# Routed-expert tile loop: table entries read in batches into registers, one joined weight buffer, and a thinner set of waits

A Trainium2 kernel in raw Bass, reviewed for correctness before it was run.

## The reference

~~~python
import numpy as np
import jax
import jax.numpy as jnp
def _softmax(x, axis=-1):
    return jax.nn.softmax(x, axis=axis)
def _gelu(x):
    return jax.nn.gelu(x, approximate=True)
def _silu(x):
    return jax.nn.silu(x)
def _sigmoid(x):
    return jax.nn.sigmoid(x)
def _layernorm(x, axis=-1, eps=1e-05):
    m = jnp.mean(x, axis=axis, keepdims=True)
    v = jnp.var(x, axis=axis, keepdims=True)
    return (x - m) / jnp.sqrt(v + eps)
def _scatter_add(tgt, idx, src, axis=0):
    return tgt.at[idx].add(src)
def _segment_sum(src, seg, n):
    return jax.ops.segment_sum(src, seg, n)
kernel_name = 'mk_adj_ffn_d1_adj_r2_f8a32e'
def setup_inputs(seed: int=0):
    np.random.seed(seed)
    _w = jnp.asarray
    def _rec_inputs():
        import jax
        import jax.numpy as jnp
        _gk = jax.random.key(seed)
        x = -0.0005207 + 1.001 * jax.random.normal(jax.random.fold_in(_gk, 1), (2048, 128), jnp.float32)
        _a = jax.random.bernoulli(jax.random.fold_in(_gk, 2), 0.00390625, (2048, 2048))
        _a = jnp.logical_or(_a, jnp.swapaxes(_a, -1, -2))
        _a = jnp.logical_or(_a, jnp.eye(2048, dtype=bool))
        _af = _a.astype(jnp.float32)
        _af = _af * jax.random.uniform(jax.random.fold_in(_gk, 3), (2048, 2048), jnp.float32, 0.05, 1)
        adj = _af
        return (x, adj)
    x, adj = _rec_inputs()
    def _L0_gnn_setup():
        import jax, jax.numpy as jnp
        import numpy as np
        key = jax.random.key(seed)
        k1, k2, k3, k4 = jax.random.split(key, 4)
        N, F_in, F_out = (4096, 128, 128)
        x = jax.random.normal(k1, (N, F_in), dtype=jnp.float32)
        adj = jax.random.uniform(k2, (N, N), dtype=jnp.float32)
        lim = 1.0 / np.sqrt(F_in)
        W = jax.random.uniform(k3, (F_out, F_in), dtype=jnp.float32, minval=-lim, maxval=lim)
        b = jax.random.uniform(k4, (F_out,), dtype=jnp.float32, minval=-lim, maxval=lim)
        return {'x': x, 'adj': adj, 'W': W, 'b': b}
    _L0_gnn_all = _L0_gnn_setup()
    _L0_gnn_in = {k: v for k, v in _L0_gnn_all.items() if k in ('W', 'b')}
    del _L0_gnn_all
    def _L0_ffn_setup():
        import jax, jax.numpy as jnp
        import numpy as np
        D_MODEL = 128
        N_EXPERTS = 16
        HIDDEN = 256
        SCALE = 0.02
        key = jax.random.key(seed)
        ks = jax.random.split(key, 5)
        x = jax.random.normal(ks[0], (4, 4096, D_MODEL), dtype=jnp.float32)
        gate_w = jax.random.normal(ks[1], (D_MODEL, N_EXPERTS), dtype=jnp.float32) * SCALE
        gate_b = jnp.zeros((N_EXPERTS,), dtype=jnp.float32)
        w1 = jax.random.normal(ks[2], (N_EXPERTS, D_MODEL, HIDDEN), dtype=jnp.float32) * SCALE
        w2 = jax.random.normal(ks[3], (N_EXPERTS, D_MODEL, HIDDEN), dtype=jnp.float32) * SCALE
        w3 = jax.random.normal(ks[4], (N_EXPERTS, HIDDEN, D_MODEL), dtype=jnp.float32) * SCALE
        return {'x': x, 'gate_w': gate_w, 'gate_b': gate_b, 'w1': w1, 'w2': w2, 'w3': w3}
    _L0_ffn_all = _L0_ffn_setup()
    _L0_ffn_in = {k: v for k, v in _L0_ffn_all.items() if k in ('gate_w', 'gate_b', 'w1', 'w2', 'w3')}
    del _L0_ffn_all
    return {'x': x, 'adj': adj, 'L0_gnn_W': _L0_gnn_in['W'], 'L0_gnn_b': _L0_gnn_in['b'], 'L0_ffn_gate_w': _L0_ffn_in['gate_w'], 'L0_ffn_gate_b': _L0_ffn_in['gate_b'], 'L0_ffn_w1': _L0_ffn_in['w1'], 'L0_ffn_w2': _L0_ffn_in['w2'], 'L0_ffn_w3': _L0_ffn_in['w3']}
def reference(x, adj, L0_gnn_W, L0_gnn_b, L0_ffn_gate_w, L0_ffn_gate_b, L0_ffn_w1, L0_ffn_w2, L0_ffn_w3):
    import jax
    import jax.numpy as jnp
    def _L0_gnn_ref(x, adj, W, b):
        import jax, jax.numpy as jnp
        import numpy as np
        N = adj.shape[0]
        adj = adj + jnp.eye(N, dtype=adj.dtype)
        deg = adj.sum(axis=1)
        deg_inv_sqrt = deg ** (-0.5)
        deg_inv_sqrt = jnp.where(jnp.isinf(deg_inv_sqrt), 0.0, deg_inv_sqrt)
        adj_normalized = deg_inv_sqrt[:, None] * adj * deg_inv_sqrt[None, :]
        support = x @ W.T + b
        return adj_normalized @ support
    def _L0_ffn_ref(x, gate_w, gate_b, w1, w2, w3):
        import jax, jax.numpy as jnp
        import numpy as np
        D_MODEL = 128
        N_EXPERTS = 16
        HIDDEN = 256
        SCALE = 0.02
        n_experts = w1.shape[0]
        logits = jnp.einsum('bsd,de->bse', x, gate_w) + gate_b
        probs = jax.nn.softmax(logits, axis=-1)
        top_probs, top_idx = jax.lax.top_k(probs, 2)
        top_probs = top_probs / jnp.sum(top_probs, axis=-1, keepdims=True)
        dispatch = jnp.sum(jax.nn.one_hot(top_idx, n_experts, dtype=x.dtype) * top_probs[..., None], axis=-2)
        h1 = jnp.einsum('bsd,edh->bseh', x, w1)
        h2 = jnp.einsum('bsd,edh->bseh', x, w2)
        hidden = jax.nn.silu(h1) * h2
        expert_out = jnp.einsum('bseh,eho->bseo', hidden, w3)
        return jnp.einsum('bseo,bse->bso', expert_out, dispatch)
    x = x + _L0_gnn_ref(_layernorm(x, axis=-1), adj, L0_gnn_W, L0_gnn_b)
    x = x + _L0_ffn_ref(_layernorm(x, axis=-1)[None], L0_ffn_gate_w, L0_ffn_gate_b, L0_ffn_w1, L0_ffn_w2, L0_ffn_w3)[0]
    return x
_drawn_inputs = setup_inputs
def setup_inputs(seed=0):
    import zlib
    import numpy as np
    out = dict(_drawn_inputs(seed))
    spreads = {'L0_ffn_gate_b': (0.0, 0.8)}
    factors = {'L0_ffn_gate_w': 8.0, 'L0_ffn_w1': 8.0, 'L0_ffn_w2': 8.0, 'L0_ffn_w3': 8.0}
    for name, (base, spread) in spreads.items():
        noise = np.random.default_rng([zlib.crc32(name.encode()), seed]).standard_normal(out[name].shape)
        drawn = base * np.exp(spread * noise) if base else spread * noise
        out[name] = jnp.asarray(drawn.astype(out[name].dtype))
    for name, factor in factors.items():
        out[name] = (out[name] * factor).astype(out[name].dtype)
    return out
~~~

## The kernel before

This version passed the check below.

Parts that the change does not touch are left out, as marked.

~~~python
from contextlib import ExitStack
import numpy as np
import concourse.bass as bass
from concourse import mybir
F32 = mybir.dt.float32
BF16 = mybir.dt.bfloat16
I32 = mybir.dt.int32
U32 = mybir.dt.uint32
ALU = mybir.AluOpType
ACT = mybir.ActivationFunctionType
AX_X = mybir.AxisListType.X
P = 128
BANK = 512
EPS = 1e-5
def graph_moe(nc, x, adj, w_gnn, b_gnn, gate_w, gate_b, w1, w2, w3, out):
    N, D = x.shape
    E, _, HID = w1.shape
    NT = N // P
    TOPK = 2
    RING = 4
    EAGER = BANK // P
    NPAIR = NT // 2
    XG = BANK // D
    NXG = NT // XG
    BLOCKS = BANK // P
    GROUPS = NT // BLOCKS
    HALF = N // 2
    HC = HID // P
    REGION = P + N
    NULL_ROW = E * REGION
    SLOTS = TOPK * N
    NTILE = SLOTS // P + E - 1
    ROW = D + 2
    NTP = NTILE + 1
    assert D == P and HC == 2 and 2 * HID == BANK and NT % RING == 0 and EAGER == RING
    with ExitStack() as ctx:
        def sb(name, shape, dtype=F32):
            return ctx.enter_context(nc.sbuf_tensor(name, shape, dtype))
        def sem(name):
            return ctx.enter_context(nc.semaphore(name))
        x_sorted = nc.dram_tensor("x_sorted", [NULL_ROW + P, ROW], F32, kind="Internal").ap()
        y_tokens = nc.dram_tensor("y_tokens", [SLOTS, D], F32, kind="Internal").ap()
        adjT = sb("adjT", [P, NT * N])
        a_rows = sb("a_rows", [P, RING, N])
        folded = sb("folded", [P, 2, HALF])
# ... lines 46 to 59 left out
        region_row = sb("region_row", [1, E])
        region_col = sb("region_col", [NTP, E])
        tile_no = sb("tile_no", [NTP, 1])
        tile_row = sb("tile_row", [NTP, 1])
        dest = sb("dest", [P, NT, TOPK], I32)
        minus_half = sb("minus_half", [P, NT])
# ... lines 66 to 91 left out
        slot = sb("slot", [P, 2, TOPK, 2], U32)
        cnt = sb("cnt", [NTP, E])
        cnt_up = sb("cnt_up", [NTP, E], I32)
        tiles_i = sb("tiles_i", [NTP, E], I32)
        tiles_f = sb("tiles_f", [NTP, E])
        zeros_e = sb("zeros_e", [NTP, E])
        upto = sb("upto", [NTP, E])
        prior = sb("prior", [NTP, E])
        end_row = sb("end_row", [NTP, E])
        passed = sb("passed", [NTP, E])
        is_own = sb("is_own", [NTP, E])
        n_passed = sb("n_passed", [NTP, 1])
        live = sb("live", [NTP, 1])
        start_sum = sb("start_sum", [NTP, 1])
        table_col = sb("table_col", [NTP, 2])
        table = sb("table", [1, 2 * NTP], I32)
        meta = sb("meta", [P, RING, 2])
        y_dest = sb("y_dest", [P, RING, 1])
        w12_at, w3_at, z_at = 0, EAGER * N, 8 * N
        w12 = adjT[:, w12_at:w12_at + E * BANK]
        w3s = adjT[:, w3_at:w3_at + E * HID]
        z_buf = adjT[:, z_at:z_at + NT * TOPK * D].rearrange("p (i k d) -> p i k d", k=TOPK, d=D)
        late = a_rows[:].rearrange("p u n -> p (u n)")
        used = 0
        def over(shape, pattern=None, **sizes):
            nonlocal used
            n = int(np.prod(shape))
            part = late[:, used:used + n]
            used += n
            return part.rearrange(pattern, **sizes) if pattern else part
        acc_sb = over([2, 2, P], "p (c t n) -> p c t n", c=2, t=2)
        rows = over([2, 2, TOPK, ROW], "p (c t k n) -> p c t k n", c=2, t=2, k=TOPK)
        xT2 = over([2, 2, P], "p (c t n) -> p c t n", c=2, t=2)
        xg = over([RING, ROW], "p (u n) -> p u n", u=RING)
        xgT = over([2, P], "p (u n) -> p u n", u=2)
        sil = over([2, HID], "p (u n) -> p u n", u=2)
        hid = over([2, HID], "p (u n) -> p u n", u=2)
        hidT = over([2, HID], "p (u n) -> p u n", u=2)
        y_out = over([RING, D], "p (u n) -> p u n", u=RING)
        assert used <= RING * N
        bank = [ctx.enter_context(nc.psum_tensor(f"bank{i}", [P, BANK], F32)) for i in range(8)]
# ... lines 133 to 175 left out
        count_psum = sem("count_psum")
        tab_step = sem("tab_step")
        tab_psum = sem("tab_psum")
        table_ready = sem("table_ready")
        w_loaded = sem("w_loaded")
        xg_loaded = [sem(f"xg_loaded{i}") for i in range(RING)]
        xgT_psum = sem("xgT_psum")
        xgT_ready = sem("xgT_ready")
        meta_ready = sem("meta_ready")
        h_psum = sem("h_psum")
        sil_ready = sem("sil_ready")
        hid_ready = sem("hid_ready")
        hidT_psum = sem("hidT_psum")
        hidT_ready = sem("hidT_ready")
        y_psum = sem("y_psum")
        y_ready = sem("y_ready")
        y_sent = [sem(f"y_sent{i}") for i in range(RING)]
        z_loaded = [sem(f"z_loaded{i}") for i in range(RING)]
        z_sum = sem("z_sum")
        out_ready = sem("out_ready")
        out_sent = sem("out_sent")
        NCONST = 14
        LAG = 3
        FULL = NTILE - LAG
        assert FULL % RING == 0
        def steps(eng, step):
            head = LAG + RING
            for s in range(head):
                step(s, s % RING, s // RING, range(min(s, LAG) + 1))
            with eng.Fori(0, FULL // RING - 1) as r:
                for s in range(head, head + RING):
                    step(RING * r + s, s % RING, r + s // RING, range(LAG + 1))
            for s in range(NTILE, NTILE + LAG):
                step(s, s % RING, s // RING, range(s - NTILE + 1, LAG + 1))
        block = ctx.enter_context(nc.Block())
        @block.sync
        def _(sp):
            x_v = x.rearrange("(i p) d -> p i d", p=P)
            for g in range(NXG):
                part = slice(g * XG, (g + 1) * XG)
                sp.dma_start(x_mid[:, part], x_v[:, part]).then_inc(x_loaded[g], 16)
            def load_rows(k, u):
                sp.dma_start(a_rows[:, u, :], adj[bass.ds(k * P, P), :]).then_inc(a_loaded[u], 16)
            for u in range(RING):
                load_rows(u, u)
            with sp.Fori(0, NT // RING - 1) as r:
                for u in range(RING):
                    sp.wait_ge(transposed, (RING * r + u + 1) * GROUPS)
                    sp.wait_ge(fold_done, RING * r + u + 1)
                    load_rows(RING * r + u + RING, u)
            sp.wait_ge(consts, NCONST)
            for e in range(E + 1):
                sp.dma_start(x_sorted[e * REGION:e * REGION + P, :], pad[:]).then_inc(pads_sent, 16)
            sp.wait_ge(eager_done, 1)
            w12_v = w12.rearrange("p (e n) -> p e n", e=E)
            sp.dma_start(w12_v[:, :, 0:HID], w1.rearrange("e d h -> d e h")).then_inc(w_loaded, 16)
            sp.dma_start(w12_v[:, :, HID:BANK], w2.rearrange("e d h -> d e h")).then_inc(w_loaded, 16)
            sp.wait_ge(acc_done, 1)
            for c in range(HC):
                sp.dma_start(w3s.rearrange("p (e c d) -> p e c d", e=E, c=HC)[:, :, c, :],
                             w3[:, c * P:(c + 1) * P, :].rearrange("e h d -> h e d")).then_inc(w_loaded, 16)
            for i in range(2):
                sp.wait_ge(rows_sent[i], 16 * 2 * TOPK * NPAIR // 2)
            sp.wait_ge(pads_sent, 16 * (E + 1))
            sp.wait_ge(table_ready, 1)
            def load_tile(t, u):
                first = sp.value_load(table[0:1, bass.ds(t, 1)], min_val=0, max_val=NULL_ROW)
                sp.dma_start(xg[:, u, :], x_sorted[bass.ds(first, P), :]).then_inc(xg_loaded[u], 16)
            for t in range(RING):
                load_tile(t, t)
            rounds = NTILE // RING
            with sp.Fori(0, rounds - 1) as r:
                for u in range(RING):
                    sp.wait_ge(meta_ready, RING * r + u + 1)
                    load_tile(RING * r + u + RING, u)
            for t in range(RING * rounds, NTILE):
                sp.wait_ge(meta_ready, t - RING + 1)
                load_tile(t, t % RING)
            for u in range(RING):
                sp.wait_ge(y_sent[u], 16 * len(range(u, NTILE, RING)))
            z_dram = y_tokens.rearrange("(i p k) d -> p i (k d)", p=P, k=TOPK)
            for q in range(RING):
                part = slice(q * NT // RING, (q + 1) * NT // RING)
                sp.dma_start(z_buf[:, part].rearrange("p i k d -> p i (k d)"), z_dram[:, part]).then_inc(z_loaded[q], 16)
            out_v = out.rearrange("(i p) d -> p i d", p=P)
            for q in range(RING):
                part = slice(q * NT // RING, (q + 1) * NT // RING)
                sp.wait_ge(out_ready, q + 1)
                sp.dma_start(out_v[:, part], x_mid[:, part]).then_inc(out_sent, 16)
            sp.wait_ge(out_sent, 16 * RING)
        @block.gpsimd
        def _(pool):
            nc.gpsimd.memset(ident[:], 0.0).then_inc(fill, 1)
            nc.gpsimd.memset(before[:], 1.0).then_inc(fill, 1)
            nc.gpsimd.memset(pad[:], 0.0).then_inc(fill, 1)
            pool.wait_ge(fill, 3)
# ... lines 272 to 288 left out
            def x_root(g):
                pool.wait_ge(x_var_ready, g + 1)
                part = slice(g * XG, (g + 1) * XG)
                nc.gpsimd.tensor_tensor(x_rstd[:, part], x_var[:, part], minus_half[:, part],
                                        ALU.pow).then_inc(x_rstd_ready, 1)
            def fold(k, u, q, first=False):
                pool.wait_ge(a_loaded[u], 16 * (q + 1))
                if not first:
                    pool.wait_ge(row_step, 3 * (k - 1) - 2)
                nc.gpsimd.tensor_tensor(folded[:, u % 2, :], a_rows[:, u, 0:HALF], a_rows[:, u, HALF:N],
                                        ALU.add).then_inc(fold_done, 1)
            def take_root(k):
                pool.wait_ge(row_step, 3 * k + 3)
                nc.gpsimd.tensor_tensor(root[:, bass.ds(k, 1)], degree[:, bass.ds(k, 1)],
                                        minus_half[:, 0:1], ALU.pow).then_inc(root_ready, 1)
            pool.wait_ge(consts, 2)
            x_root(0)
            x_root(1)
            for k in range(RING):
                fold(k, k, 0, first=k < 2)
                if k == 0:
                    x_root(2)
# ... lines 311 to 321 left out
            def send_rows(c, u):
                pool.wait_ge(slot_ready, c + 1)
                pool.wait_ge(dest_ready, c + 1)
                for t in range(2):
                    for k in range(TOPK):
                        nc.gpsimd.indirect_dma_start(
                            x_sorted, bass.IndirectOffsetOnAxis(ap=slot[:, u, k, t:t + 1], axis=0),
                            rows[:, u, t, k, :], None).then_inc(rows_sent[u], 16)
            pair_root(0)
            for c in range(NPAIR):
                if c + 1 < NPAIR:
                    pair_root(c + 1)
                send_rows(c, c % 2)
            for t in range(NTILE):
                u = t % RING
                pool.wait_ge(y_ready, t + 1)
                nc.gpsimd.indirect_dma_start(
                    y_tokens, bass.IndirectOffsetOnAxis(ap=y_dest[:, u, :].bitcast(U32), axis=0),
                    y_out[:, u, :], None, bounds_check=SLOTS - 1, oob_is_err=False).then_inc(y_sent[u], 16)
        @block.tensor
        def _(pe):
            pe.wait_ge(consts, 3)
            pe.wait_ge(par_loaded, 16 * 4)
            nc.tensor.transpose(bank[4][:, 0:P], w_nat[:], ident[:])
            nc.tensor.matmul(bank[4][:, P:P + D], ones_row[:], b_row[:], start=True, stop=True).then_inc(wb_psum, 1)
            def support_transpose(g):
                pe.wait_ge(xn_ready, (g + 1) * XG)
                if g >= 2:
                    pe.wait_ge(xnt_ready, g - 1)
                for i in range(XG):
                    mm = nc.tensor.transpose(bank[5 + g % 2][:, i * P:(i + 1) * P], support[:, g * XG + i, :], ident[:])
                mm.then_inc(xnt_psum, 1)
            def support_product(g):
# ... lines 355 to 363 left out
            blocks = adjT[:].rearrange("p (i j n) -> p i j n", i=NT, j=NT)
            def transpose_rows(k, u, q, first=False):
                pe.wait_ge(a_loaded[u], 16 * (q + 1))
                for g in range(GROUPS):
                    if not first:
                        pe.wait_ge(copied, (k - 1) * GROUPS + g + 1)
                    for j in range(BLOCKS):
                        at = (g * BLOCKS + j) * P
                        mm = nc.tensor.transpose(bank[g][:, j * P:(j + 1) * P], a_rows[:, u, at:at + P], ident[:])
                    mm.then_inc(transposed, 1)
            def eager(j, u, start=False, stop=False):
                pe.wait_ge(scale_step, 3 * j + 2)
                mm = nc.tensor.matmul(bank[4][:], scaled_now[:, u, :], blocks[:, 0:EAGER, j, :],
                                      start=start, stop=stop)
                if stop:
                    mm.then_inc(eager_done, 1)
            def eager_at(j, u):
                pe.wait_ge(scale_step, 3 * j + 2)
                v = adjT[:, 0:EAGER * N].rearrange("p (i m) -> p i m", i=EAGER)
                nc.tensor.matmul(bank[4][:], scaled_now[:, u, :], v[:, :, bass.ds(j * P, P)],
                                 start=False, stop=False)
            support_transpose(0)
            for k in range(RING):
                transpose_rows(k, k, 0, first=k == 0)
                if k + 1 < NXG:
                    support_transpose(k + 1)
# ... lines 390 to 398 left out
            def gather(c, lo, hi):
# ... lines 400 to 402 left out
                for j in range(lo, hi):
                    mm = nc.tensor.matmul(acc[:, 0:2 * P], scaled[:, j, :], blocks[:, 2 * c:2 * c + 2, j, :],
                                          start=j == 0, stop=j == NT - 1)
                if hi == NT:
                    mm.then_inc(acc_done, 1)
            def back(c):
                pe.wait_ge(acc_copied, c + 1)
                for t in range(2):
                    mm = nc.tensor.transpose(bank[2][:, t * P:(t + 1) * P], acc_sb[:, c % 2, t, :], ident[:])
                mm.then_inc(back_psum, 1)
            def turn_rows(c):
                pe.wait_ge(rows_ready, c + 1)
                for t in range(2):
                    mm = nc.tensor.transpose(bank[3][:, t * P:(t + 1) * P], rows[:, c % 2, t, 0, 0:D], ident[:])
                mm.then_inc(rowsT_psum, 1)
            def logits(c):
                pe.wait_ge(rowsT_ready, c + 1)
                for t in range(2):
                    o = bank[5][:, t * E:(t + 1) * E]
                    nc.tensor.matmul(o, xT2[:, c % 2, t, :], gate_sb[:], start=True, stop=False)
                    mm = nc.tensor.matmul(o, ones_row[:], gate_b_row[:], start=False, stop=True)
                mm.then_inc(logits_psum, 1)
            def ranks(c):
# ... lines 426 to 428 left out
                for t in range(2):
                    o = bank[6][:, t * E:(t + 1) * E]
                    nc.tensor.matmul(o, ones_row[:], region_row[:], start=True, stop=False)
                    nc.tensor.matmul(o, ones[:], members[:, c % 2, :], start=False, stop=False)
                    if t:
                        nc.tensor.matmul(o, ones[:], member[:, c % 2, 0, :], start=False, stop=False)
                    mm = nc.tensor.matmul(o, before[:], member[:, c % 2, t, :], start=False, stop=True)
                mm.then_inc(rank_psum, 1)
            pe.wait_ge(scale_step, 3 * NT)
# ... lines 438 to 456 left out
                gather(c + 1, 7, 11)
                logits(c)
                gather(c + 1, 11, NT)
            back(NPAIR - 1)
            ranks(NPAIR - 2)
            turn_rows(NPAIR - 1)
            logits(NPAIR - 1)
            ranks(NPAIR - 1)
            pe.wait_ge(members_ready, 2 * NPAIR)
            nc.tensor.matmul(bank[4][0:NTP, 0:E], ones[:, 0:NTP], members[:, NPAIR % 2, :],
                             start=True, stop=True).then_inc(count_psum, 1)
            pe.wait_ge(tab_step, 14)
            for n in range(2):
                mm = nc.tensor.matmul(bank[7][0:1, n * NTP:(n + 1) * NTP], table_col[:, n:n + 1],
                                      ident[0:NTP, 0:NTP], start=True, stop=True)
            mm.then_inc(tab_psum, 1)
            pe.wait_ge(table_ready, 1)
            pe.wait_ge(w_loaded, 16 * 4)
            def step(s, u, q, stages):
                if 0 in stages:
                    pe.wait_ge(xg_loaded[u], 16 * (q + 1))
                    nc.tensor.transpose(bank[u % 2][:, 0:P], xg[:, u, 0:D], ident[:]).then_inc(xgT_psum, 1)
                if 1 in stages:
                    v = (u - 1) % 2
                    ex = pe.value_load(table[0:1, bass.ds(s - 1 + NTP, 1)], min_val=0, max_val=E - 1)
                    pe.wait_ge(xgT_ready, s)
                    nc.tensor.matmul(bank[2 + v][:], xgT[:, v, :], w12[:, bass.ds(ex * BANK, BANK)],
                                     start=True, stop=True).then_inc(h_psum, 1)
                if 2 in stages:
                    v = u % 2
                    pe.wait_ge(hid_ready, s - 1)
                    for c in range(HC):
                        mm = nc.tensor.transpose(bank[4 + v][:, c * P:(c + 1) * P], hid[:, v, c * P:(c + 1) * P],
                                                 ident[:])
                    mm.then_inc(hidT_psum, 1)
                if 3 in stages:
                    v = (u - 3) % 2
                    ex = pe.value_load(table[0:1, bass.ds(s - 3 + NTP, 1)], min_val=0, max_val=E - 1)
                    pe.wait_ge(hidT_ready, s - 2)
                    if not isinstance(s, int) or s >= 5:
                        pe.wait_ge(y_ready, s - 4)
                    for c in range(HC):
                        mm = nc.tensor.matmul(bank[6 + v][:, 0:D], hidT[:, v, c * P:(c + 1) * P],
                                              w3s[:, bass.ds(ex * HID + c * D, D)], start=c == 0, stop=c == HC - 1)
                    mm.then_inc(y_psum, 1)
            steps(pe, step)
        @block.scalar
        def _(act):
            act.dma_start(w_nat[:], w_gnn).then_inc(par_loaded, 16)
            act.dma_start(b_row[:], b_gnn.rearrange("(a n) -> a n", a=1)).then_inc(par_loaded, 16)
            act.dma_start(gate_sb[:], gate_w).then_inc(par_loaded, 16)
            act.dma_start(gate_b_row[:], gate_b.rearrange("(a n) -> a n", a=1)).then_inc(par_loaded, 16)
            act.wait_ge(wb_psum, 1)
            nc.scalar.copy(w_t[:], bank[4][:, 0:P]).then_inc(wb_ready, 1)
            nc.scalar.copy(b_all[:], bank[4][:, P:P + D]).then_inc(wb_ready, 1)
            def copy_xn(g):
                act.wait_ge(xnt_psum, g + 1)
                if g >= 2:
                    act.wait_ge(sup_psum, g - 1)
                nc.scalar.copy(xn_t[:, g % 2, :], bank[5 + g % 2][:]).then_inc(xnt_ready, 1)
            def copy_rows(k):
                for g in range(GROUPS):
                    act.wait_ge(transposed, k * GROUPS + g + 1)
                    nc.scalar.copy(adjT[:, bass.ds(k * N + g * BANK, BANK)], bank[g][:]).then_inc(copied, 1)
            copy_xn(0)
            for k in range(RING):
# ... lines 523 to 534 left out
                    act.wait_ge(acc_done, c - 1)
                    src = bank[c % 2][:, 0:2 * P]
                nc.scalar.copy(acc_sb[:, c % 2].rearrange("p t n -> p (t n)"), src).then_inc(acc_copied, 1)
            def route(c):
                if c >= 2:
                    act.wait_ge(rows_sent[c % 2], 16 * 2 * TOPK * (c // 2))
                nc.scalar.copy(rows[:, c % 2, :, :, D + 1].bitcast(I32), dest[:, 2 * c:2 * c + 2, :]).then_inc(dest_ready, 1)
                act.wait_ge(rowsT_psum, c + 1)
                nc.scalar.copy(xT2[:, c % 2].rearrange("p t n -> p (t n)"), bank[3][:, 0:2 * P]).then_inc(rowsT_ready, 1)
                act.wait_ge(gap_ready, c + 1)
                nc.scalar.activation(e_gap[:], gap[:], ACT.Exp).then_inc(e_ready, 1)
            act.wait_ge(consts, NCONST)
            copy_acc(0)
            copy_acc(1)
            for c in range(NPAIR):
                route(c)
                if c >= 1 and c + 1 < NPAIR:
                    copy_acc(c + 1)
            def step(s, u, q, stages):
                if 1 in stages:
                    v = (u - 1) % 2
                    act.wait_ge(h_psum, s)
                    nc.scalar.activation(sil[:, v, :], bank[2 + v][:, 0:HID], ACT.Silu).then_inc(sil_ready, 1)
                if 2 in stages:
                    v = u % 2
                    act.wait_ge(hidT_psum, s - 1)
                    nc.scalar.copy(hidT[:, v, :], bank[4 + v][:, 0:HID]).then_inc(hidT_ready, 1)
            steps(act, step)
        @block.vector
        def _(dve):
            def x_moments(g):
                at = 2 * XG * g
                dve.wait_ge(x_loaded[g], 16)
                for n in range(XG):
                    nc.vector.bn_stats(x_stats[:, g * XG + n, :], x_mid[:, g * XG + n, :]).then_inc(x_stat, 1)
                for n in range(XG):
                    dve.wait_ge(x_stat, at + n + 1)
                    nc.vector.bn_aggr(x_mv[:, g * XG + n, :], x_stats[:, g * XG + n, :]).then_inc(x_stat, 1)
                dve.wait_ge(x_stat, at + 2 * XG)
                part = slice(g * XG, (g + 1) * XG)
                nc.vector.tensor_scalar(x_var[:, part], x_mv[:, part, 1], EPS, None, ALU.add).then_inc(x_var_ready, 1)
            def normalise_x(g):
                dve.wait_ge(x_rstd_ready, g + 1)
                for i in range(g * XG, (g + 1) * XG):
                    nc.vector.tensor_scalar(support[:, i, :], x_mid[:, i, :], x_mv[:, i, 0:1], x_rstd[:, i:i + 1],
                                            ALU.subtract, ALU.mult).then_inc(xn_ready, 1)
            def add_b(g):
                dve.wait_ge(sup_psum, g + 1)
# ... lines 583 to 586 left out
            def sum_rows(k, u):
                dve.wait_ge(fold_done, k + 1)
                col = bass.ds(k, 1)
                nc.vector.tensor_reduce(row_sum[:, col], folded[:, u % 2, :], AX_X, ALU.add).then_inc(row_step, 1)
                dve.wait_ge(row_step, 3 * k + 1)
                nc.vector.tensor_scalar(no_degree[:, col], row_sum[:, col], -1.0, None, ALU.is_equal).then_inc(row_step, 1)
                dve.wait_ge(row_step, 3 * k + 2)
                nc.vector.scalar_tensor_tensor(out=degree[:, col], in0=row_sum[:, col], scalar=1.0,
                                               in1=no_degree[:, col], op0=ALU.add, op1=ALU.add).then_inc(row_step, 1)
            def scale_rows(k, u, first=False):
                col = bass.ds(k, 1)
                dve.wait_ge(root_ready, k + 1)
                if isinstance(k, int) and k < NXG:
                    dve.wait_ge(sup_ready, k + 1)
                nc.vector.tensor_tensor(dinv[:, col], root[:, col], no_degree[:, col], ALU.subtract).then_inc(scale_step, 1)
                dve.wait_ge(scale_step, 3 * k + 1)
                if not first:
                    dve.wait_ge(transposed, k * GROUPS + 1)
                nc.vector.tensor_scalar(scaled_now[:, u, :], support[:, bass.ds(k, 1), :].rearrange("p a d -> p (a d)"),
                                        dinv[:, col], None, ALU.mult).then_inc(scale_step, 1)
                dve.wait_ge(scale_step, 3 * k + 2)
                nc.vector.tensor_copy(scaled[:, bass.ds(k, 1), :].rearrange("p a d -> p (a d)"),
                                      scaled_now[:, u, :])
                nc.vector.scalar_tensor_tensor(
                    out=x_mid[:, bass.ds(k, 1), :].rearrange("p a d -> p (a d)"), in0=scaled_now[:, u, :],
                    scalar=dinv[:, col], in1=x_mid[:, bass.ds(k, 1), :].rearrange("p a d -> p (a d)"),
                    op0=ALU.mult, op1=ALU.add).then_inc(scale_step, 1)
            x_moments(0)
            x_moments(1)
# ... lines 616 to 619 left out
            for k in range(RING):
# ... lines 621 to 624 left out
                if k:
                    scale_rows(k - 1, k - 1, first=True)
            with dve.Fori(0, NT // RING - 1) as r:
                for u in range(RING):
# ... lines 629 to 632 left out
            def mix(c):
                dve.wait_ge(back_psum, c + 1)
                for t in range(2):
                    i = 2 * c + t
                    nc.vector.scalar_tensor_tensor(out=x_mid[:, i, :], in0=bank[2][:, t * P:(t + 1) * P],
                                                   scalar=dinv[:, i:i + 1], in1=x_mid[:, i, :],
                                                   op0=ALU.mult, op1=ALU.add).then_inc(mix_step, 1)
                for t in range(2):
                    dve.wait_ge(mix_step, 6 * c + 1 + t)
# ... lines 642 to 645 left out
                dve.wait_ge(mix_step, 6 * c + 6)
                nc.vector.tensor_scalar(var[:], mv[:, :, 1], EPS, None, ALU.add).then_inc(var_ready, 1)
            def fill_rows(c):
                dve.wait_ge(rstd_ready, c + 1)
                if c >= 2:
                    dve.wait_ge(rows_sent[c % 2], 16 * 2 * TOPK * (c // 2))
                for k in range(TOPK):
                    for t in range(2):
                        v = nc.vector.tensor_scalar(rows[:, c % 2, t, k, 0:D], x_mid[:, 2 * c + t, :], mv[:, t, 0:1],
                                                    rstd[:, t:t + 1], ALU.subtract, ALU.mult)
                    if k == 0:
                        v.then_inc(rows_ready, 1)
            def choose(c):
                at = 6 * c
                dve.wait_ge(logits_psum, c + 1)
                for t in range(2):
                    nc.vector.max(best[:, t, :], bank[5][:, t * E:(t + 1) * E]).then_inc(pick_step, 1)
                dve.wait_ge(pick_step, at + 2)
                nc.vector.tensor_tensor(gap[:], best[:, :, 1], best[:, :, 0], ALU.subtract).then_inc(gap_ready, 1)
                for t in range(2):
                    v = nc.vector.max_index(best_at[:, t, :], best[:, t, :], bank[5][:, t * E:(t + 1) * E])
                v.then_inc(pick_step, 1)
                dve.wait_ge(pick_step, at + 3)
                for k in range(TOPK):
                    v = nc.vector.tensor_tensor(chosen[:, k], iota_e[:].unsqueeze(1).to_broadcast([P, 2, E]),
                                                best_at[:, :, k:k + 1].to_broadcast([P, 2, E]), ALU.is_equal)
                v.then_inc(pick_step, 1)
                dve.wait_ge(pick_step, at + 4)
                nc.vector.tensor_tensor(member[:, c % 2], chosen[:, 0], chosen[:, 1], ALU.add).then_inc(member_ready, 1)
                dve.wait_ge(member_ready, c + 1)
# ... lines 676 to 680 left out
                dve.wait_ge(e_ready, c + 1)
                nc.vector.tensor_scalar(e_sum[:], e_gap[:], 1.0, None, ALU.add).then_inc(pick_step, 1)
                dve.wait_ge(pick_step, at + 5)
                nc.vector.reciprocal(rows[:, c % 2, :, 0, D], e_sum[:]).then_inc(pick_step, 1)
            def place(c):
                dve.wait_ge(pick_step, 6 * c + 6)
                nc.vector.tensor_tensor(rows[:, c % 2, :, 1, D], e_gap[:], rows[:, c % 2, :, 0, D], ALU.mult)
                dve.wait_ge(rank_psum, c + 1)
                for k in range(TOPK):
                    v = nc.vector.tensor_tensor(picked[:, k], chosen[:, k],
                                                bank[6][:, 0:2 * E].rearrange("p (t e) -> p t e", t=2), ALU.mult)
                v.then_inc(gate_step, 1)
                dve.wait_ge(gate_step, 2 * c + 1)
# ... lines 694 to 706 left out
            def link(v):
                chain[0] += 1
                v.then_inc(tab_step, 1)
                dve.wait_ge(tab_step, chain[0])
            dve.wait_ge(count_psum, 1)
            link(nc.vector.tensor_copy(cnt[:], bank[4][0:NTP, 0:E]))
            link(nc.vector.tensor_scalar(cnt_up[:], cnt[:], float(P - 1), None, ALU.add))
            link(nc.vector.tensor_scalar(tiles_i[:], cnt_up[:], P.bit_length() - 1, None, ALU.arith_shift_right))
            link(nc.vector.tensor_copy(tiles_f[:], tiles_i[:]))
            link(nc.vector.tensor_tensor_scan(upto[:], tiles_f[:], zeros_e[:], 0.0, ALU.add, ALU.add))
            link(nc.vector.tensor_tensor(prior[:], upto[:], tiles_f[:], ALU.subtract))
            link(nc.vector.scalar_tensor_tensor(out=end_row[:], in0=prior[:], scalar=float(P), in1=cnt[:],
                                                op0=ALU.mult, op1=ALU.add))
            link(nc.vector.tensor_tensor(end_row[:], end_row[:], region_col[:], ALU.add))
            link(nc.vector.tensor_scalar(passed[:], upto[:], tile_no[:], 0.0, ALU.is_le, ALU.add, accum_out=n_passed[:]))
            link(nc.vector.scalar_tensor_tensor(out=is_own[:], in0=prior[:], scalar=tile_no[:], in1=passed[:],
                                                op0=ALU.is_le, op1=ALU.subtract))
            link(nc.vector.scalar_tensor_tensor(out=end_row[:], in0=is_own[:], scalar=1.0, in1=end_row[:],
                                                op0=ALU.mult, op1=ALU.mult, accum_out=start_sum[:]))
            link(nc.vector.tensor_scalar(live[:], n_passed[:], float(E), None, ALU.is_lt))
            link(nc.vector.tensor_scalar(start_sum[:], start_sum[:], tile_row[:], float(-NULL_ROW), ALU.subtract, ALU.add))
            nc.vector.tensor_scalar(table_col[:, 0:1], start_sum[:], live[:], float(NULL_ROW), ALU.mult, ALU.add)
            nc.vector.tensor_scalar(table_col[:, 1:2], n_passed[:], float(E - 1), None, ALU.min).then_inc(tab_step, 1)
            dve.wait_ge(tab_psum, 1)
            nc.vector.tensor_copy(table[:], bank[7][0:1, 0:2 * NTP]).then_inc(table_ready, 1)
            def step(s, u, q, stages):
                if 0 in stages:
                    dve.wait_ge(xgT_psum, s + 1)
                    nc.vector.tensor_copy(xgT[:, u % 2, :], bank[u % 2][:, 0:P]).then_inc(xgT_ready, 1)
                    dve.wait_ge(xg_loaded[u], 16 * (q + 1))
                    if not isinstance(s, int) or s >= RING:
                        dve.wait_ge(y_ready, s - LAG)
                    nc.vector.tensor_copy(meta[:, u, :], xg[:, u, D:ROW]).then_inc(meta_ready, 1)
                if 1 in stages:
                    v = (u - 1) % 2
                    dve.wait_ge(sil_ready, s)
                    nc.vector.tensor_tensor(hid[:, v, :], sil[:, v, :], bank[2 + v][:, HID:BANK],
                                            ALU.mult).then_inc(hid_ready, 1)
                if 3 in stages:
                    v, w = (u - 3) % 2, (u - 3) % RING
                    dve.wait_ge(y_psum, s - 2)
                    if not isinstance(s, int) or s - LAG >= RING:
                        dve.wait_ge(y_sent[w], 16 * (q_of(s, q, u)))
                    dve.wait_ge(meta_ready, s - 2)
                    nc.vector.tensor_copy(y_dest[:, w, :], meta[:, w, 1:2])
                    nc.vector.tensor_scalar(y_out[:, w, :], bank[6 + v][:, 0:D], meta[:, w, 0:1], None,
                                            ALU.mult).then_inc(y_ready, 1)
            def q_of(s, q, u):
                return q - (1 if u < LAG else 0)
            steps(dve, step)
            per = NT // RING
            for q in range(RING):
# ... lines 759 to 765 left out
_INS = ["x", "adj", "L0_gnn_W", "L0_gnn_b", "L0_ffn_gate_w", "L0_ffn_gate_b", "L0_ffn_w1", "L0_ffn_w2", "L0_ffn_w3"]
def kernel(**inputs):
    import concourse.bacc as bacc
    from concourse.bass_utils import run_bass_kernel_spmd
    nc = bacc.Bacc("TRN2", target_bir_lowering=False, num_devices=1)
    arrays, args = {}, []
    for name in _INS:
        a = np.ascontiguousarray(inputs[name])
        arrays[f"in_{name}"] = a
        args.append(nc.dram_tensor(f"in_{name}", a.shape, mybir.dt.from_np(a.dtype), kind="ExternalInput").ap())
    out = nc.dram_tensor("out", inputs["x"].shape, F32, kind="ExternalOutput").ap()
    graph_moe(nc, *args, out)
    r = run_bass_kernel_spmd(nc, [arrays], core_ids=[0])
    return r.results[0]["out"]
~~~

## The change

The change lowers the sequencer work per tile in the expert phase. The tile table is read several entries at a time with `load_values`, and it now holds a ready-made column offset (`expert * WROW`), so each entry serves both weight products of its tile. The three weight matrices of an expert lie side by side in `w_all`, loaded once the region of `adjT` beneath is free. Waits in the PE and DVE steps that other waits already cover are dropped.

~~~diff
--- before.py
+++ after.py
@@ -1,5 +1,6 @@
 from contextlib import ExitStack
+from itertools import count
 import numpy as np
 import concourse.bass as bass
 from concourse import mybir
 F32 = mybir.dt.float32
@@ -106,11 +107,11 @@
         table_col = sb("table_col", [NTP, 2])
         table = sb("table", [1, 2 * NTP], I32)
         meta = sb("meta", [P, RING, 2])
         y_dest = sb("y_dest", [P, RING, 1])
-        w12_at, w3_at, z_at = 0, EAGER * N, 8 * N
-        w12 = adjT[:, w12_at:w12_at + E * BANK]
-        w3s = adjT[:, w3_at:w3_at + E * HID]
+        WROW = BANK + HID
+        w_all = adjT[:, 0:E * WROW]
+        z_at = 8 * N
         z_buf = adjT[:, z_at:z_at + NT * TOPK * D].rearrange("p (i k d) -> p i k d", k=TOPK, d=D)
         late = a_rows[:].rearrange("p u n -> p (u n)")
         used = 0
         def over(shape, pattern=None, **sizes):
@@ -194,20 +195,31 @@
         z_sum = sem("z_sum")
         out_ready = sem("out_ready")
         out_sent = sem("out_sent")
         NCONST = 14
+        serial = count()
         LAG = 3
         FULL = NTILE - LAG
         assert FULL % RING == 0
-        def steps(eng, step):
+        def load_values(eng, first, n, most):
+            regs = [eng.alloc_register(f"{eng.engine}_entry{i}_{next(serial)}") for i in range(n)]
+            eng.load(regs, table[0:1, bass.ds(first, n)])
+            return [eng.snap(reg, min_val=0, max_val=most) for reg in regs]
+        def steps(eng, step, load_weight_columns=None):
+            load = load_weight_columns or (lambda first, n: None)
             head = LAG + RING
+            v = load(0, head - 1)
             for s in range(head):
-                step(s, s % RING, s // RING, range(min(s, LAG) + 1))
+                step(s, s % RING, s // RING, range(min(s, LAG) + 1), lambda n: v[s - n])
             with eng.Fori(0, FULL // RING - 1) as r:
-                for s in range(head, head + RING):
-                    step(RING * r + s, s % RING, r + s // RING, range(LAG + 1))
-            for s in range(NTILE, NTILE + LAG):
-                step(s, s % RING, s // RING, range(s - NTILE + 1, LAG + 1))
+                v = load(RING * r + RING, RING + LAG - 1)
+                for i in range(RING):
+                    s = head + i
+                    step(RING * r + s, s % RING, r + s // RING, range(LAG + 1), lambda n: v[i + LAG - n])
+            v = load(NTILE - LAG, LAG)
+            for i in range(LAG):
+                s = NTILE + i
+                step(s, s % RING, s // RING, range(i + 1, LAG + 1), lambda n: v[i + LAG - n])
         block = ctx.enter_context(nc.Block())
         @block.sync
         def _(sp):
             x_v = x.rearrange("(i p) d -> p i d", p=P)
@@ -226,32 +238,34 @@
             sp.wait_ge(consts, NCONST)
             for e in range(E + 1):
                 sp.dma_start(x_sorted[e * REGION:e * REGION + P, :], pad[:]).then_inc(pads_sent, 16)
             sp.wait_ge(eager_done, 1)
-            w12_v = w12.rearrange("p (e n) -> p e n", e=E)
-            sp.dma_start(w12_v[:, :, 0:HID], w1.rearrange("e d h -> d e h")).then_inc(w_loaded, 16)
-            sp.dma_start(w12_v[:, :, HID:BANK], w2.rearrange("e d h -> d e h")).then_inc(w_loaded, 16)
             sp.wait_ge(acc_done, 1)
+            w_v = w_all.rearrange("p (e n) -> p e n", e=E)
+            sp.dma_start(w_v[:, :, 0:HID], w1.rearrange("e d h -> d e h")).then_inc(w_loaded, 16)
+            sp.dma_start(w_v[:, :, HID:BANK], w2.rearrange("e d h -> d e h")).then_inc(w_loaded, 16)
             for c in range(HC):
-                sp.dma_start(w3s.rearrange("p (e c d) -> p e c d", e=E, c=HC)[:, :, c, :],
+                sp.dma_start(w_v[:, :, BANK + c * D:BANK + (c + 1) * D],
                              w3[:, c * P:(c + 1) * P, :].rearrange("e h d -> h e d")).then_inc(w_loaded, 16)
             for i in range(2):
                 sp.wait_ge(rows_sent[i], 16 * 2 * TOPK * NPAIR // 2)
             sp.wait_ge(pads_sent, 16 * (E + 1))
             sp.wait_ge(table_ready, 1)
-            def load_tile(t, u):
-                first = sp.value_load(table[0:1, bass.ds(t, 1)], min_val=0, max_val=NULL_ROW)
+            def load_tile(first, u):
                 sp.dma_start(xg[:, u, :], x_sorted[bass.ds(first, P), :]).then_inc(xg_loaded[u], 16)
+            first = load_values(sp, 0, RING, NULL_ROW)
             for t in range(RING):
-                load_tile(t, t)
+                load_tile(first[t], t)
             rounds = NTILE // RING
             with sp.Fori(0, rounds - 1) as r:
+                first = load_values(sp, RING * r + RING, RING, NULL_ROW)
                 for u in range(RING):
                     sp.wait_ge(meta_ready, RING * r + u + 1)
-                    load_tile(RING * r + u + RING, u)
+                    load_tile(first[u], u)
+            first = load_values(sp, RING * rounds, NTILE - RING * rounds, NULL_ROW)
             for t in range(RING * rounds, NTILE):
                 sp.wait_ge(meta_ready, t - RING + 1)
-                load_tile(t, t % RING)
+                load_tile(first[t % RING], t % RING)
             for u in range(RING):
                 sp.wait_ge(y_sent[u], 16 * len(range(u, NTILE, RING)))
             z_dram = y_tokens.rearrange("(i p k) d -> p i (k d)", p=P, k=TOPK)
             for q in range(RING):
@@ -471,17 +485,16 @@
                                       ident[0:NTP, 0:NTP], start=True, stop=True)
             mm.then_inc(tab_psum, 1)
             pe.wait_ge(table_ready, 1)
             pe.wait_ge(w_loaded, 16 * 4)
-            def step(s, u, q, stages):
+            def step(s, u, q, stages, at):
                 if 0 in stages:
                     pe.wait_ge(xg_loaded[u], 16 * (q + 1))
                     nc.tensor.transpose(bank[u % 2][:, 0:P], xg[:, u, 0:D], ident[:]).then_inc(xgT_psum, 1)
                 if 1 in stages:
                     v = (u - 1) % 2
-                    ex = pe.value_load(table[0:1, bass.ds(s - 1 + NTP, 1)], min_val=0, max_val=E - 1)
                     pe.wait_ge(xgT_ready, s)
-                    nc.tensor.matmul(bank[2 + v][:], xgT[:, v, :], w12[:, bass.ds(ex * BANK, BANK)],
+                    nc.tensor.matmul(bank[2 + v][:], xgT[:, v, :], w_all[:, bass.ds(at(1), BANK)],
                                      start=True, stop=True).then_inc(h_psum, 1)
                 if 2 in stages:
                     v = u % 2
                     pe.wait_ge(hid_ready, s - 1)
@@ -490,17 +503,14 @@
                                                  ident[:])
                     mm.then_inc(hidT_psum, 1)
                 if 3 in stages:
                     v = (u - 3) % 2
-                    ex = pe.value_load(table[0:1, bass.ds(s - 3 + NTP, 1)], min_val=0, max_val=E - 1)
                     pe.wait_ge(hidT_ready, s - 2)
-                    if not isinstance(s, int) or s >= 5:
-                        pe.wait_ge(y_ready, s - 4)
                     for c in range(HC):
                         mm = nc.tensor.matmul(bank[6 + v][:, 0:D], hidT[:, v, c * P:(c + 1) * P],
-                                              w3s[:, bass.ds(ex * HID + c * D, D)], start=c == 0, stop=c == HC - 1)
+                                              w_all[:, bass.ds(at(3) + (BANK + c * D), D)], start=c == 0, stop=c == HC - 1)
                     mm.then_inc(y_psum, 1)
-            steps(pe, step)
+            steps(pe, step, lambda first, n: load_values(pe, first + NTP, n, (E - 1) * WROW))
         @block.scalar
         def _(act):
             act.dma_start(w_nat[:], w_gnn).then_inc(par_loaded, 16)
             act.dma_start(b_row[:], b_gnn.rearrange("(a n) -> a n", a=1)).then_inc(par_loaded, 16)
@@ -549,9 +559,9 @@
             for c in range(NPAIR):
                 route(c)
                 if c >= 1 and c + 1 < NPAIR:
                     copy_acc(c + 1)
-            def step(s, u, q, stages):
+            def step(s, u, q, stages, at):
                 if 1 in stages:
                     v = (u - 1) % 2
                     act.wait_ge(h_psum, s)
                     nc.scalar.activation(sil[:, v, :], bank[2 + v][:, 0:HID], ACT.Silu).then_inc(sil_ready, 1)
@@ -725,16 +735,16 @@
                                                 op0=ALU.mult, op1=ALU.mult, accum_out=start_sum[:]))
             link(nc.vector.tensor_scalar(live[:], n_passed[:], float(E), None, ALU.is_lt))
             link(nc.vector.tensor_scalar(start_sum[:], start_sum[:], tile_row[:], float(-NULL_ROW), ALU.subtract, ALU.add))
             nc.vector.tensor_scalar(table_col[:, 0:1], start_sum[:], live[:], float(NULL_ROW), ALU.mult, ALU.add)
-            nc.vector.tensor_scalar(table_col[:, 1:2], n_passed[:], float(E - 1), None, ALU.min).then_inc(tab_step, 1)
+            nc.vector.tensor_scalar(table_col[:, 1:2], n_passed[:], float(E - 1), float(WROW), ALU.min,
+                                    ALU.mult).then_inc(tab_step, 1)
             dve.wait_ge(tab_psum, 1)
             nc.vector.tensor_copy(table[:], bank[7][0:1, 0:2 * NTP]).then_inc(table_ready, 1)
-            def step(s, u, q, stages):
+            def step(s, u, q, stages, at):
                 if 0 in stages:
                     dve.wait_ge(xgT_psum, s + 1)
                     nc.vector.tensor_copy(xgT[:, u % 2, :], bank[u % 2][:, 0:P]).then_inc(xgT_ready, 1)
-                    dve.wait_ge(xg_loaded[u], 16 * (q + 1))
                     if not isinstance(s, int) or s >= RING:
                         dve.wait_ge(y_ready, s - LAG)
                     nc.vector.tensor_copy(meta[:, u, :], xg[:, u, D:ROW]).then_inc(meta_ready, 1)
                 if 1 in stages:
~~~

## The check

The check is the build for the chip, then a run in the instruction-level simulator with its race detector on. The run must end, and the outputs must be finite and agree with the reference within bounds. The ways it can end:

A. it passes
B. a data race: two accesses to the same memory (SBUF, PSUM or DRAM) that nothing orders, a PSUM bank conflict among them
C. a semaphore race: a wait that different increments can meet, or an increment or clear that is not ordered with a wait and can change what the wait sees
D. deadlock or hang: instructions wait on each other for ever, whether the build finds the cycle, the simulator stops, or the run times out
E. NaN or inf turns up in an output or on the way
F. wrong values: finite, but they differ from the reference by more than the check allows
G. a read of memory that was never written or still holds another tile's data, or an access out of bounds
H. the build refuses the kernel: no space, an operand or instruction that the hardware rules do not allow, or a check of the builder such as low-precision accumulation
I. the chip stops the program with an error

## The review, before the run

Sizes: NT=16, NTILE=47, NTP=48, WROW=768, LAG=3, RING=4. The main loop has 10 trips.

**Joined weights.** `w_all` covers columns 0..12287 of `adjT`; `z_buf` starts at 16384. The eager products read 0..8191. The first gather counted by `acc_done` reads row blocks 4 and 5, which are 8192..12287. SP waits for `eager_done` and `acc_done` before all four weight DMAs. The later gathers start at 12288. PE still waits for `w_loaded` at 64. Safe.

**Offsets.** The table holds `min(n_passed, 15) * 768`, at most 11520, exact in fp32. The last slice ends at 11520+640+128 = 12288, in bounds.

**Register indices.** The head loads tiles 0..5 and uses `v[s-n]`, at most `v[5]`. The loop loads from 4r+4. Step 4r+7+i with lag n needs tile 4r+7+i-n, which is index i+3-n, in 0..5. The tail loads 44..46 with the same index. SP loads 0..3, then 4r+4 onwards, then 44..46 with `first[t % RING]`, where 44%4 = 0. The lambdas are called inside their own step, so late binding does no harm. ACT and DVE never call `at`.

**Builder.** A list of registers passed to `eng.load` is new here. At most six entries are needed at once, so exhaustion looks unlikely.

**DVE wait on `xg_loaded` removed.** `dve.wait_ge(xgT_psum, s + 1)` follows a PE transpose that itself waited for `xg_loaded[u]`. The `meta` copy is ordered through PE. Safe.

**PE wait on `y_ready` removed.** This deserves the least trust. Stage 3 for tile t runs in PE step t+3 and writes `bank[6 + t % 2]`. DVE reads tile t-2 from that bank in DVE step t+1, stage 3. The old `pe.wait_ge(y_ready, s - 4)` ordered exactly this pair.

In a full step, PE stage 1 waits `xgT_ready >= t+3`. The DVE copy of tile t+2 meets that wait in DVE step t+2, after the step t+1 read in DVE order. So the wait is redundant in the head, the loop and PE step 47, all of which run stage 1 (or have no earlier user of the bank).

The tail drops stages:
- PE step 48 runs stages 2 and 3. Stage 2 waits `hid_ready >= 47`, met in DVE step 47 stage 1, after the tile 43 read in DVE step 46. Bank 7 is covered.
- PE step 49 runs stage 3 alone, for tile 46, in bank 6. Its only wait is `hidT_ready >= 47`. That leads back through ACT's copy and PE's transpose to `hid_ready` 47, which is DVE step 47 **stage 1**. DVE reads tile 44 out of bank 6 in DVE step 47 **stage 3**, after that increment.

Nothing PE has waited on includes that read. PE's latest `xgT_ready` wait is 47, from the start of DVE step 46. DVE may also be held before the read by `y_sent[0]`, a DMA that PE does not follow.

The last matmul pair into `bank[6][:, 0:D]` and the `y_out` read of `bank[6 + v][:, 0:D]` for tile 44 are therefore unordered. They touch the same columns of one PSUM bank. The Trainium skill's "PSUM — Partial Sum Buffer" page says that a TensorE write meeting a VectorE read in one bank and quadrant is an error, not a stall. The step schedule is static, so this pair occurs whatever the routing.

**Other PSUM pairs.** Banks 2 and 3 are reused under `xgT_ready`, banks 0 and 1 under the chain through `meta_ready` and `xg_loaded`, unchanged. Removing waits adds no cycle, and the `y_ready` waits on DVE and Pool remain.

Numerics and operand layouts are otherwise unchanged. Timing would probably still give right values, but a detector that follows semaphore order should report the bank 6 pair.

A 11%, B 78%, C 2%, D 1%, E 0.5%, F 1%, G 1%, H 5%, I 0.5%.

Forecast: B

## The result

The version failed with a data race.

~~~text
PsumBankConflict: PSUM bank conflict (core 0): PE WRITE(bank6) and the earlier DVE READ(bank6) both use PSUM bank 6, partitions 0-31, and nothing orders them: the earlier instruction is DVE instruction #639 and engine PE is only synchronized with DVE instructions through #637. Two engines may not access one 2048-byte PSUM bank within the same 32-partition quadrant at the same time, reads included and whether or not their bytes overlap (here partitions 0-127 on DVE and 0-127 on PE): the bank is one single-ported RAM per partition and the hardware does not arbitrate. On trn2 the NEFF runs to completion and NRT reports TRAINIUM_NC_ERROR_TYPE_PSUM_COLLISION (NRT_EXEC_COMPLETED_WITH_ERR, code 1004), a colliding read can return corrupted data and a colliding Activation or DVE write is mostly dropped; measured for every pairing of a PE write, an Activation read or write and a DVE read or write in one block, clean across quadrants and across banks. Order the two with a semaphore wait, or put them on different banks. (neuron-cc's scheduler fences such pairs, in a pass concourse does not run; Tile serializes the accesses to each PSUM bank.)
Prior Instruction I-2827 : DVE TensorScalarPtr out=[dt.float32@a_rows_set+4376:[[8192, 128], [1, 128]]] in=[dt.float32@bank6_set:[[512, 128], [1, 128]], dt.float32@meta_set:[[8, 128], [1, 1]]] op0=AluOpType.mult reverse0=False op1=AluOpType.bypass reverse1=False apply_transpose=False is_tensor_scalar_addr=False is_scalar_tensor_tensor=False is_tensor_tensor_scan=False negate_second_output=False  update:S[y_ready]++1
Current Instruction I-1682 :  PE Matmult out=[dt.float32@bank6_set:[[512, 128], [1, 128]]] in=[dt.float32@adjT_set:R[PE_tmp_1680][[32768, 128], [1, 128]], dt.float32@a_rows_set+3864:[[8192, 128], [1, 128]]] start_tensor_calc=True stop_tensor_calc=False tile_size=(128, 128) tile_position=(0, 0) 
~~~

## The repair

A later version passed the same check. Against the failing version:

~~~diff
--- before.py
+++ after.py
@@ -499,18 +499,20 @@
                     v = u % 2
                     pe.wait_ge(hid_ready, s - 1)
                     for c in range(HC):
                         mm = nc.tensor.transpose(bank[4 + v][:, c * P:(c + 1) * P], hid[:, v, c * P:(c + 1) * P],
                                                  ident[:])
                     mm.then_inc(hidT_psum, 1)
                 if 3 in stages:
                     v = (u - 3) % 2
                     pe.wait_ge(hidT_ready, s - 2)
+                    if 2 not in stages:
+                        pe.wait_ge(y_ready, s - 4)
                     for c in range(HC):
                         mm = nc.tensor.matmul(bank[6 + v][:, 0:D], hidT[:, v, c * P:(c + 1) * P],
                                               w_all[:, bass.ds(at(3) + (BANK + c * D), D)], start=c == 0, stop=c == HC - 1)
                     mm.then_inc(y_psum, 1)
             steps(pe, step, lambda first, n: load_values(pe, first + NTP, n, (E - 1) * WROW))
         @block.scalar
         def _(act):
             act.dma_start(w_nat[:], w_gnn).then_inc(par_loaded, 16)
             act.dma_start(b_row[:], b_gnn.rearrange("(a n) -> a n", a=1)).then_inc(par_loaded, 16)
~~~

## Why

The fault is the removal of these two lines from PE's stage 3:

`if not isinstance(s, int) or s >= 5:`
`pe.wait_ge(y_ready, s - 4)`

Stage 3 of PE step s writes tile s-3 into `bank[6 + v]`. The bank's previous user is tile s-5. DVE reads that tile out of the bank in its own step s-2, stage 3, with the `tensor_scalar` that increments `y_ready`. The dropped wait ordered this read before the write.

In a step that also runs stage 1, the wait is redundant. There PE has waited for `xgT_ready` to reach s. DVE meets that in its step s-1, stage 0, which comes after the read in DVE's own order.

The tail calls `step` with `range(i + 1, LAG + 1)`, so stages fall away:

- Step 47 runs stages 1, 2 and 3 and is covered as above.
- Step 48 runs stages 2 and 3. Its `pe.wait_ge(hid_ready, s - 1)` asks for 47, which DVE posts in step 47. The read of tile 43 was in DVE step 46, so it is covered.
- Step 49 runs stage 3 alone, for tile 46 in bank 6. Its only wait is `hidT_ready` at 47.

That value comes from ACT's copy, after PE's transposes in step 48, after `hid_ready` 47. DVE posts `hid_ready` 47 in stage 1 of its step 47. The read of tile 44 from bank 6 is in stage 3 of the same DVE step, after the `y_dest` copy. PE therefore knows of DVE only up to a point before the read.

The tool text fits. The current instruction is a PE `Matmult` into `bank6_set` with `start_tensor_calc=True`, the first product of a tile. The prior one is the DVE read that updates `S[y_ready]++1`. PE is synchronized through #637 and the read is #639. In DVE step 47 the `hid` product, the `y_dest` copy and the `y_out` product are three instructions in a row. The read's output at `a_rows_set+4376` is the first `y_out` slot, since the `late` pieces before it add up to 4376. That slot holds tiles divisible by 4, and 44 is one.

The repair adds, in stage 3:

`if 2 not in stages:`
`pe.wait_ge(y_ready, s - 4)`

Stage 3 without stage 2 occurs only in step 49, where the wait asks for 45. `y_ready` rises by one per tile, so 45 is posted by the read of tile 44. The increment sits on the reading instruction itself, so the wait creates a true order. It is a cure and does not merely quiet the checker. It closes no cycle: DVE's read of tile 44 needs `y_psum` at 45, which PE posts in step 47.

The repaired version passed with nothing else changed. So the missing wait mattered in step 49 only, and its removal from the head, the loop and steps 47 and 48 was sound. The register batches, the `w_all` layout, the `WROW` factor in the table and the dropped `dve.wait_ge(xg_loaded[u], 16 * (q + 1))` have nothing to do with the fault. They all stand in the passing version.

The printed message does not name the step. That follows from the stage sets and from the repair. No run shows whether the failing version's output values were right.

## On a chip

The fault is real on a chip whenever the two accesses overlap in time: the Trainium skill's "PSUM — Partial Sum Buffer" page says that the hardware neither stalls nor arbitrates, that the run ends with status 1004, and that a colliding read mostly returns wrong data. Here the read makes tile 44's rows of `y_out`. Whether the accesses would overlap depends on timing that nothing shown measures, since PE first goes through two transposes, the two products of tile 45 and a wait for an ACT copy while DVE may be held by `y_sent[0]`.

## The review in hindsight

The review was right in letter, bank, step and tile. The deciding step was to ask which wait takes over the job of the dropped one, and then to ask it again for each tail step with that step's own stage set. The sentence "DVE reads tile 44 out of bank 6 in DVE step 47 **stage 3**, after that increment" is what separates step 49 from step 48, because the same value of `hid_ready` covers one and not the other.

One remark has no support: "Timing would probably still give right values". No durations were worked out, and the review itself notes that DVE may be held before the read by `y_sent[0]`. The reason given for banks 0 and 1 also falls short, though the conclusion holds: the `meta_ready` wait before a tile's load reaches back to the tile four earlier, while the bank's previous user is the tile two earlier. PE's `xgT_ready` wait in stage 1 of the step before orders that pair. Neither remark affected the forecast.

## What to carry to other kernels

When a wait is removed because another already implies it, write down which wait that is and check that it is present in every step, above all in the prologue and epilogue of a software pipeline where stages are left out. Place the increment against the access inside the other engine's step: an increment posted in an early stage says nothing about a read in a later stage of the same step. For a reused PSUM bank, the next writer needs an order that reaches the last read of the bank, not merely an earlier instruction of the reading engine.
